# A change to a kernel

A Trainium2 kernel in raw Bass. Each change is traced through the code before it is run; then its result is given, and at the end why.

## The inputs

The reference program's inputs, by name, type and shape:

~~~text
x: float32 [16, 256, 512]
ctx_2048: float32 [16, 256, 512]
L0_attn_qkv_w: float32 [3072, 512]
L0_attn_qkv_b: float32 [3072]
L0_attn_out_w: float32 [512, 2048]
L0_attn_out_b: float32 [512]
L0_attn_sinks: float32 [32]
L0_xattn_ssm_kernel: float32 [32, 512]
L0_xattn_D: float32 [32]
L0_ffn_factors: float32 [8, 512, 512]
L0_ffn_bias: float32 [512]
~~~

## The kernel

This version passes the check below. Parts that the changes do not touch are left out, as marked.

~~~python
import math
from collections import namedtuple
from contextlib import ExitStack
import numpy as np
import concourse.bass as bass
from concourse import mybir
F32 = mybir.dt.float32
I32 = mybir.dt.int32
F32R = mybir.dt.float32r
ALU = mybir.AluOpType
ACT = mybir.ActivationFunctionType
AX = mybir.AxisListType
P = 128
B, T, D = 16, 256, 512
NT = T // P
KD = D // P
HD = 64
NKV, QM = 8, 4
NH = NKV * QM
GS = NKV // 2
NU = QM + 2
NO = GS * QM // 2
SM_SCALE = 1.0 / math.sqrt(HD)
MASKED = 1.0e30
EPS = 1e-5
SK = P + T
CH, CD = 32, 8
RANK = 8
NPAIR = CD * (CD + 1) // 2
BG = 8
NBG = B // BG
NY = BG * NPAIR
PADW = P + D
Programs = namedtuple("Programs", "sync tensor scalar gpsimd vector")
def rope_tables():
# ... lines 36 to 47 left out
    cos, sin = np.tile(cos.T, (GS, 1)), np.tile(sin.T, (GS, 1))
    key = np.stack([cos, -sin, sin], axis=1)
    return np.ascontiguousarray(np.stack([-SM_SCALE * key, key]).astype(np.float32))
def score_masks():
    q, k = np.arange(P)[:, None], np.arange(P)[None, :]
    later = np.where(k > q, MASKED, 0.0)
    return np.concatenate([later, np.zeros((P, P)), q > k, q <= k], axis=1).astype(np.float32)
def wait_apart(eng, passed, *waits):
    for s, v in waits:
        if not isinstance(v, int) or v > 0:
            eng.wait_ge(s, v)
    eng.sem_inc(passed, 1)
class Space:
    def __init__(self, nc, ctx):
# ... lines 62 to 68 left out
        ctx.enter_context(nc.sbuf_tensor("arena", [P, words], F32))
        self.base = nc.sbuf_base - 4 * words
        self.id_sb = ctx.enter_context(nc.sbuf_tensor("id_sb", [P, P], F32))
        self.queries = self.at("queries", self.big, B, KD, T)
        self.factors = self.at("factors", self.fsum, KD, D)
        self.banks = ctx.enter_context(nc.psum_tensor("banks", [P, 2 * KD, 512], F32))
    def at(self, name, first, *dims, dt=F32):
        return self.nc.alloc_sbuf_tensor_at(name, [P, *dims], dt, offset=self.base + 4 * first)
def attention_part(nc, ctx, space, conv, mix, x, wqkv, bqk, bv, wout, bout, sinks, rope, masks, ident, factors, ssm_pad,
                   dcoef, x1_dram, q2_dram, pad_dram, x1_stored, x1t_stored, qk_done, v_done, m_ready, sin_ready, v_ready,
                   qr_ready, masked, pt_masked, ot_lo, out_done, x1_ready, x1t_evac, f_in, tap_out):
    part_dram = nc.dram_tensor("x_part_rows", [B, T, D], F32).ap()
    xt_dram = nc.dram_tensor("xt_split", [B, 2, P, KD * T], F32).ap()
    def sb(name, shape, dt=F32):
        return ctx.enter_context(nc.sbuf_tensor(name, shape, dt))
    def sem(name):
        return ctx.enter_context(nc.semaphore(name))
    wh = space.at("wh", space.big, NU, KD, T, dt=F32R)
    wl = space.at("wl", space.big + NU * KD * T, NU, KD, T, dt=F32R)
    wol = space.at("wol", space.big + 2 * NU * KD * T, NO, D, dt=F32R)
    woh = space.at("woh", space.outer, NO, D, dt=F32R)
# ... lines 90 to 100 left out
    bqk_sb = sb("bqk_sb", [P, 2, QM + 1, 2])
    bo_sb = sb("bo_sb", [P, D])
    sink_sb = sb("sink_sb", [P, NH])
    mask_sb = sb("mask_sb", [P, 4 * P])
    x_in = sb("x_in", [P, NT, D])
    xn = sb("xn", [P, NT, D])
    stats = sb("stats", [P, NT, 6])
    mv = sb("mv", [P, NT, 2])
    veps = sb("veps", [P, NT])
    rstd = sb("rstd", [P, NT])
    mhalf = sb("mhalf", [P, NT])
    vv = sb("vv", [P, 2, NT, GS * HD])
    pr = sb("pr", [P, 4, 2, T])
    mx = sb("mx", [P, 4, 2 * NT])
    sk = sb("sk", [P, 4, 2 * NT])
    es = sb("es", [P, 4, 2 * NT])
    ac = sb("ac", [P, 4, 2 * NT])
    den = sb("den", [P, 4, 2 * NT])
    rden = sb("rden", [P, 4, 2 * NT])
    pT = sb("pT", [P, 2, 2, SK])
    xb = sb("xb", [P, NT, D])
    x1 = sb("x1", [P, NT, D])
    x1n = xn
    x1T = x_in[:].rearrange("p t d -> p (t d)").rearrange("p (c n) -> p c n", c=KD)
    st2 = sb("st2", [P, NT, 6])
    mv2 = sb("mv2", [P, NT, 2])
    ve2 = sb("ve2", [P, NT])
    rs2 = sb("rs2", [P, NT])
    tap0 = sb("tap0", [CH, 2])
    sP = space.banks[:, 0:GS]
    wP, pP, vP, oP = [space.banks[:, GS + i] for i in range(4)]
    def flat(a):
        return a.rearrange("p a n -> p (a n)")
    first_raw = [flat(x1[:]), flat(xb[:]), pr[:, 0:2].rearrange("p s a n -> p (s a n)"),
                 pr[:, 2:4].rearrange("p s a n -> p (s a n)")]
    second_raw = [flat(x_in[:]), flat(xn[:])]
    c_in = sem("c_in")
    id_in = sem("id_in")
    rope_in = sem("rope_in")
    mask_landed = sem("mask_landed")
    passed = sem("passed")
    raw_in = [sem(f"raw_in{i}") for i in range(4)]
    raw2_in = [sem(f"raw2_in{i}") for i in range(2)]
    hi_done = sem("hi_done")
    lo_done = sem("lo_done")
    tap_in = sem("tap_in")
    tap_added = sem("tap_added")
    x_landed = sem("x_landed")
    xb_landed = sem("xb_landed")
# ... lines 150 to 164 left out
    den_ready = sem("den_ready")
    rden_ready = sem("rden_ready")
# ... lines 167 to 171 left out
    xb_ready = sem("xb_ready")
# ... lines 173 to 177 left out
    NCONST = 4
    NM, HM = 2 * B // 2, B // 2
    NS = NU + NO // 2
    def wait(eng, s, value):
        if isinstance(value, int) and value <= 0:
            return
        eng.wait_ge(s, value)
    class Body:
        def __init__(self, m, sweep, number=None):
            self.m, self.sweep, self.number = m, sweep, number
            self.first = number == 0
            self.drain = number == NM
            self.joint = number == HM
        def here(self, p, lag):
            n = p - lag
            return not (self.first and n < 0) and not (self.drain and n >= 0)
        def window(self, p):
            return 2 * self.m + p // 4
    def bodies(body):
        for m in range(NM + 1):
            body(Body(m, 0 if m < HM else 1, m))
    def fresh(y, p):
        return y.sweep == 0 and not (y.number == HM - 1 and p >= 4)
    def x_after(y, p):
        return y.sweep == 0 and y.number != HM - 1
    def x_next(y, p, j):
        return p % 4 in (1, 2) and j == 0 and fresh(y, p)
    def late(y, lag, p):
        if y.number is None:
            return y.sweep == 1
        return 2 * y.number + p // 4 - lag >= B
    def x1_here(y, p, j):
        return p % 4 in (1, 2) and j == 0 and late(y, 3, p)
    UNIT_AT = {0: 0, 1: 1, 3: 2, 5: 3, 6: 4, 7: 5}
    V_UNIT = 4
    def unit_of(p, j):
        return UNIT_AT.get(2 * (p % 4) + j)
    def rope_index(n):
        return n if n < V_UNIT else n - 1
    RESIDUAL_AT = {3: 0, 7: 1}
    PARTS_AT = {1: [1], 2: [2, 3], 3: [4], 4: [5, 6], 5: [7], 7: [0]}
    def residual_tile(y, p, j):
        return None if y.first else RESIDUAL_AT.get(2 * (p % 4) + j)
    def parts_of(y, p, j):
        sl = 2 * (p % 4) + j
        if y.first and p < 7 or y.drain and p == 7 and j == 1:
            return []
        return PARTS_AT.get(sl, [])
    def split_now(y, p, j):
        k = 2 * p + j
        if y.first and k < NS - 2:
            return [(2 + k, 2 + k)]
        if y.number == HM - 1 and k in (9, 10, 12, 14, 15):
            n = (9, 10, 12, 14, 15).index(k)
            return [(NS + n, n)]
        if y.joint and k in (0, 13, 14, 15):
            n = NU - 1 if k == 0 else NU + k - 13
            return [(NS + n, n)]
        if y.number == HM + 1 and k == 0:
            return [(2 * NS - 1, NS - 1)]
        return []
    def placed(n, w, wo):
        if n < NU:
            return w[:, n].rearrange("p c n -> p (c n)")
        k = 2 * (n - NU)
        return wo[:, k:k + 2].rearrange("p c n -> p (c n)")
    def raw_of(i):
        if i < NS:
            b = i if i < 4 else i % 2
            return first_raw[b], raw_in[b], 16 * ((i + 2) // 2 - 1 if i >= 4 else 1)
        i -= NS
        return second_raw[i % 2], raw2_in[i % 2], 16 * (i // 2 + 1)
    def rows(a, b):
        return a[b].rearrange("(t p) d -> p t d", p=P)
    def sync(sp):
        def load_raw(i):
            gs, n = divmod(i, NS)
            dst, landed, _ = raw_of(i)
            if n < NU:
                sp.dma_start(dst.rearrange("p (c n) -> p c n", c=KD), wqkv[gs, n]).then_inc(landed, 16)
            else:
                sp.dma_start(dst.rearrange("p (c n) -> p c n", c=2), wout[gs, n - NU]).then_inc(landed, 16)
        sp.dma_start(x_in[:], rows(x, 0)).then_inc(x_landed, 16)
        load_raw(0)
# ... lines 262 to 269 left out
        load_raw(3)
        sp.wait_ge(lo_done, 1)
        load_raw(4)
        sp.dma_start(mask_sb[:], masks).then_inc(mask_landed, 16)
        sp.wait_ge(lo_done, 2)
        load_raw(5)
        sp.dma_start(sink_sb[:], sinks.partition_broadcast(P)).then_inc(c_in, 16)
        for s in range(2):
            sp.dma_start(bv_sb[:, s], bv[s].partition_broadcast(P)).then_inc(c_in, 16)
        sp.dma_start(bo_sb[:], bout.partition_broadcast(P)).then_inc(c_in, 16)
        def x_save(v, s):
            sp.wait_ge(xt_lo, 2 * v + 2)
            for part, t in enumerate((xTh, xTl)):
                sp.dma_start(xt_dram[v, part], t[:, s].rearrange("p c q -> p (c q)").bitcast(F32)).then_inc(xt_saved[s], 16)
        def x_reload(y, v, s):
            wait(sp, qk_done, (QM + 1) * (v - 1))
            wait(sp, v_done, v - 1)
            sp.wait_ge(xt_saved[s], 32 * HM)
            for part, t in enumerate((xTh, xTl)):
                sp.dma_start(t[:, s].rearrange("p c q -> p (c q)").bitcast(F32), xt_dram[v - B, part]).then_inc(xt_loaded[s], 16)
        def x_load(v):
            sp.wait_ge(xn_ready, 2 * v)
            sp.dma_start(x_in[:], rows(x, v)).then_inc(x_landed, 16)
        def first_body():
            x_save(0, 0)
            sp.wait_ge(lo_done, 5)
            load_raw(6)
            x_load(2)
            sp.wait_ge(lo_done, 6)
            load_raw(7)
            sp.wait_ge(lo_done, 7)
            load_raw(8)
            x_save(1, 1)
            sp.wait_ge(lo_done, 8)
            load_raw(9)
            sp.dma_start(tap0[:, 0:1], ssm_pad[:, P - 1:P], allow_slow_non_contiguous=True).then_inc(tap_in, 16)
            sp.dma_start(tap0[:, 1:2], dcoef).then_inc(tap_in, 16)
            sp.dma_start(pad_dram, ssm_pad).then_inc(tap_in, 16)
            sp.wait_ge(lo_done, NS)
            sp.dma_start(xb[:], rows(x, 0)).then_inc(xb_landed, 16)
            x_load(3)
            x_save(2, 0)
        def body(y):
            m = y.m
            if y.first:
                first_body()
                return
            if y.number == 1:
                sp.wait_ge(tap_added, 1)
                sp.wait_ge(tap_in, 48)
                sp.dma_start(pad_dram[:, P - 1:P], tap0[:, 0:1], allow_slow_non_contiguous=True).then_inc(tap_out, 16)
            if y.drain:
                conv.first_loads(sp)
            for a in range(2):
                w = 2 * m + a
                if fresh(y, 4 * a):
                    if y.number != HM - 1:
                        x_load(w + 2)
                    x_save(w + 1, 1 - a)
                elif not (y.drain or y.number == NM - 1 and a == 1):
                    x_reload(y, w + 1, 1 - a)
                if y.number == HM - 1 and a == 1:
                    sp.wait_ge(xt_done, 2 * B)
                    for n in range(NU):
                        wait(sp, lo_done, 0 if n < 2 else NS + n - 1)
                        load_raw(NS + n)
                if y.joint:
                    for n in (NU + 2 * a, NU + 2 * a + 1):
                        sp.wait_ge(lo_done, NS + n - 1)
                        load_raw(NS + n)
                if late(y, 3, 4 * a):
                    sp.wait_ge(x1t_evac, 2 * (w - 3 - B) + 2)
                    sp.dma_start(q2_dram[w - 3 - B], x1T).then_inc(x1t_stored, 16)
                r = w - 2
                old = late(y, 2, 4 * a)
                sp.wait_ge(x1_ready, 2 * r + 2)
                sp.dma_start(rows(x1_dram if old else part_dram, r - B if old else r), x1[:]).then_inc(x1_stored, 16)
                if not (y.drain and a == 1):
                    if late(y, 1, 4 * a):
                        sp.wait_ge(x1_stored, 16 * (r + 2 - B))
                        sp.dma_start(xb[:], rows(part_dram, r + 1 - B)).then_inc(xb_landed, 16)
                    else:
                        sp.dma_start(xb[:], rows(x, r + 1)).then_inc(xb_landed, 16)
        bodies(body)
        sp.wait_ge(x1t_evac, 2 * B)
        sp.dma_start(q2_dram[B - 1], x1T).then_inc(x1t_stored, 16)
    def tensor(pe):
        pe.wait_ge(id_in, 16)
        def x_transposes(v, t):
            pe.wait_ge(xn_ready, 2 * v + t + 1)
            wait(pe, m_ready, 0 if isinstance(v, int) and v == 0 else (QM + 1) * (v - 1) + 2 + t)
            wait(pe, xt_lo, 2 * v + t)
            for c in range(KD):
                last = pe.transpose(wP[:, c * P:(c + 1) * P], xn[:, t, c * P:(c + 1) * P], id_sb[:])
            last.then_inc(xt_done, 1)
        def x1_transposes(r, t, roped):
            n = 2 * (r - B) + t
            pe.wait_ge(x1n_ready, n + 1)
            pe.wait_ge(m_ready, roped)
            wait(pe, x1t_evac, n)
            for c in range(KD):
                last = pe.transpose(wP[:, c * P:(c + 1) * P], x1n[:, t, c * P:(c + 1) * P], id_sb[:])
            last.then_inc(x1t_done, 1)
        def unit_free(y, p, n):
# ... lines 374 to 376 left out
            elif n == 0:
                wait(pe, m_ready, (QM + 1) * v)
            else:
                pe.wait_ge(m_ready, (QM + 1) * v + n)
            if n in (2, 3):
                if fresh(y, p):
# ... lines 383 to 385 left out
        def unit(y, p, n):
            v = y.window(p)
            s = p // 4
            if n == 0:
                if y.sweep:
                    pe.wait_ge(xt_loaded[s], 32 * (y.m - HM + 1))
                else:
                    pe.wait_ge(xt_lo, 2 * v + 2)
            if (y.first or y.joint) and p < 4:
                pe.wait_ge(lo_done, NS * y.sweep + n + 1)
            unit_free(y, p, n)
            steps = [(wh, xTh), (wh, xTl), (wl, xTh)]
            if n == V_UNIT:
                for t in range(NT):
                    for c in range(KD):
                        for i, (w, a) in enumerate(steps):
                            last = pe.matmul(wP[:, t * T:(t + 1) * T], a[:, s, c, t * P:(t + 1) * P], w[:, n, c, :],
                                             start=(c == 0 and i == 0), stop=(c == KD - 1 and i == 2))
                last.then_inc(v_done, 1)
            else:
                for h in range(2):
                    for c in range(KD):
                        for i, (w, a) in enumerate(steps):
                            last = pe.matmul(wP[:, h * T:(h + 1) * T], w[:, n, c, h * P:(h + 1) * P], a[:, s, c, :],
                                             start=(c == 0 and i == 0), stop=(c == KD - 1 and i == 2))
                last.then_inc(qk_done, 1)
        def scores(y, p):
            v = y.window(p - 2)
            g = 8 * y.m + p - 2
            pe.wait_ge(qr_ready, (QM + 1) * v + (p - 2) % 4 + 2)
            wait(pe, masked, 2 * g)
            kslot = ((p - 2) // 4) % 2
            for t in range(NT):
                for h in range(2):
                    for r in range(GS):
                        rr = slice(r * 32, r * 32 + 32)
                        last = pe.matmul(sP[:, r, t * P:P + 2 * t * P], qT[rr, p % 2, h, t * P:(t + 1) * P],
                                         kT[rr, kslot, h, 0:(t + 1) * P], start=(h == 0), stop=(h == 1))
            last.then_inc(s_done, 1)
        def p_transposes(y, p, j):
            h = 16 * y.m + 2 * (p - 3) + j
            pe.wait_ge(pn_ready, h + 1)
            wait(pe, pt_masked, h)
            for a in range(2):
                for t in range(NT):
                    last = pe.transpose(pP[:, (2 * a + t) * P:(2 * a + t + 1) * P],
                                        pr[:, (2 * p + 2 + j) % 4, a, t * P:(t + 1) * P], id_sb[:])
            last.then_inc(pt_done, 1)
        def pv(y, u, j):
            h = 16 * y.m + 2 * u + j
            s = j % 2
            pe.wait_ge(pt_masked, h + 1)
            pe.wait_ge(v_ready, y.window(u) + 1)
            wait(pe, ot_lo, h)
            for k in range(NT):
                for a in range(2):
                    g = 2 * j + a
                    last = pe.matmul(vP[a * HD:(a + 1) * HD, k * P:T], vv[:, (u // 4) % 2, k, g * HD:(g + 1) * HD],
                                     pT[:, s, a, 2 * k * P:2 * P + k * P], start=(k == 0), stop=(k == 1))
            last.then_inc(pv_done, 1)
        def out_projection(y, p, s):
            back = 1 if s == 0 else 2
            v = y.window(p) - back
            o = (p // 4 - back) % 2
            t, k = divmod(s, 4)
            if t == 0:
                pe.wait_ge(ot_lo, 8 * v + 2 * k + 2)
            if y.number in (0, 1):
                pe.wait_ge(lo_done, NU + k + 1)
            if y.number in (HM, HM + 1):
                if 2 * y.number + p // 4 - back == B and t == 0:
                    pe.wait_ge(lo_done, NS + NU + k + 1)
            if k == 0:
                wait(pe, x1_ready, 2 * v + t)
            steps = [(oTh, woh), (oTl, woh), (oTh, wol)]
            for c in (2 * k, 2 * k + 1):
                for n, (a, w) in enumerate(steps):
                    last = pe.matmul(oP[:], a[:, o, c, t * P:(t + 1) * P], w[:, c, :],
                                     start=(c == 0 and n == 0), stop=(c == NO - 1 and n == 2))
            last.then_inc(out_done, 1)
        for t in range(NT):
            x_transposes(0, t)
        def body(y):
            for p in range(8):
                for j in range(2):
                    if y.here(p, 3):
                        p_transposes(y, p, j)
                    n = unit_of(p, j)
                    if n is not None and not y.drain:
                        unit(y, p, n)
                    if x_next(y, p, j):
                        x_transposes(y.window(p) + 1, p % 4 - 1)
                    elif x1_here(y, p, j):
                        x1_transposes(y.window(p) - 3, p % 4 - 1,
                                      (QM + 1) * 2 * B if y.drain else (QM + 1) * y.window(p) + 1 + p % 4)
                    if j == 0 and y.here(p, 2):
                        scores(y, p)
                    u, jj = (p - 4, 1) if j == 0 else (p - 3, 0)
                    if y.here(u, 0):
                        pv(y, u, jj)
                    for s in parts_of(y, p, j):
                        out_projection(y, p, s)
        bodies(body)
        conv.first_products(pe)
        for t in range(NT):
            x1_transposes(2 * B - 1, t, (QM + 1) * 2 * B)
    def scalar(act):
        def split_high(i, n):
            src, landed, count = raw_of(i)
            act.wait_ge(landed, count)
            if i >= NS and n < NU:
                if n == V_UNIT:
                    act.wait_ge(v_done, B)
                else:
                    act.wait_ge(qk_done, (QM + 1) * (B - 1) + rope_index(n) + 1)
            elif i >= NS:
                act.wait_ge(out_done, 8 * (B - 1) + 4 + n - NU + 1)
            act.copy(placed(n, wh, woh), src).then_inc(hi_done, 1)
        def x_high(v, s, t, saves):
            act.wait_ge(xt_done, 2 * v + t + 1)
            wait(act, qk_done, (QM + 1) * (v - 1))
            wait(act, v_done, v - 1)
            wait(act, xt_saved[s], 32 * saves)
            act.copy(xTh[:, s, :, t * P:(t + 1) * P], wP[:].rearrange("p (c n) -> p c n", c=KD)).then_inc(xt_hi, 1)
        def bent(y, p, i):
            v = y.window(p)
            s = (p // 4 + i) % 2
            act.wait_ge(qk_done, (QM + 1) * v + i + 1)
            wait(act, qr_ready, (QM + 1) * v + i - 1)
            for half in range(2):
                last = act.activation(m2[:, s, 1 - half], wP[:, half * T:(half + 1) * T], ACT.Identity,
                                      bias=bqk_sb[:, y.sweep, i, half:half + 1])
            last.then_inc(bent_ready, 1)
        def exps(y, p, j):
            h = 16 * y.m + 2 * (p - 2) + j
            s = (2 * p + j) % 4
            act.wait_ge(masked, h + 1)
            wait(act, den_ready, h - 3)
            for a in range(2):
                for t in range(NT):
                    cols = slice(t * P, (t + 1) * P)
                    i = 2 * a + t
                    act.activation(pr[:, s, a, cols], pr[:, s, a, cols], ACT.Exp, bias=mx[:, s, i:i + 1],
                                   scale=-1.0, accum_out=ac[:, s, i:i + 1])
            act.wait_ge(sk_ready, h + 1)
            act.activation(es[:, s, :], sk[:, s, :], ACT.Exp).then_inc(es_ready, 1)
        def p_evac(y, p, j):
            h = 16 * y.m + 2 * (p - 3) + j
            act.wait_ge(pt_done, h + 1)
            wait(act, pv_done, h - 1)
            act.copy(pT[:, j, :, 0:P], pP[:].rearrange("p (a k) -> p a k", a=2)[:, :, 0:P]).then_inc(pt_evac, 1)
        def o_high(y, u, j):
            h = 16 * y.m + 2 * u + j
            c = 2 * (u % 4) + j
            act.wait_ge(pv_done, h + 1)
            wait(act, out_done, 8 * (y.window(u) - 2) + 4 + c // 2 + 1)
            act.copy(oTh[:, (u // 4) % 2, c], vP[:, 0:T]).then_inc(ot_hi, 1)
        def x1_evac(r, t):
            n = 2 * (r - B) + t
            act.wait_ge(x1t_done, n + 1)
            wait(act, x1t_stored, 16 * (r - B))
            act.copy(x1T[:, :, t * P:(t + 1) * P], wP[:].rearrange("p (c n) -> p c n", c=KD)).then_inc(x1t_evac, 1)
        split_high(0, 0)
        x_high(0, 0, 0, 0)
        x_high(0, 0, 1, 0)
        split_high(1, 1)
        act.wait_ge(rope_in, 48)
        def body(y):
            for p in range(8):
                for j in range(2):
                    if y.here(p, 3):
                        p_evac(y, p, j)
                    n = unit_of(p, j)
                    if n is not None and n != V_UNIT and not y.drain:
                        bent(y, p, rope_index(n))
                    if x_next(y, p, j):
                        x_high(y.window(p) + 1, (p // 4 + 1) % 2, p % 4 - 1, y.m + p // 4)
                    elif x1_here(y, p, j):
                        x1_evac(y.window(p) - 3, p % 4 - 1)
                    u, jj = (p - 4, 1) if j == 0 else (p - 3, 0)
                    if y.here(u, 0):
                        o_high(y, u, jj)
                    if y.here(p, 2):
                        exps(y, p, j)
                    for i, n in split_now(y, p, j):
                        split_high(i, n)
                if y.drain and p == 4:
                    mix.factors_high(act)
                if y.drain and p in (6, 7):
                    conv.first_queries(act, p - 6)
        bodies(body)
        for t in range(NT):
            x1_evac(2 * B - 1, t)
    def gpsimd(pool):
        pool.memset(mhalf[:], -0.5).then_inc(mhalf_set, 1)
        pool.wait_ge(mhalf_set, 1)
        def power(src, dst, ready, done, n):
            pool.wait_ge(ready, n)
            pool.tensor_tensor(dst[:], src[:], mhalf[:], ALU.pow).then_inc(done, 1)
        def rotate(y, p, i):
            v = y.window(p)
            g = 4 * v + i - 1
            s = (p // 4 + i) % 2
            pool.wait_ge(bent_ready, (QM + 1) * v + i + 1)
            if y.first and p == 0 and i == 0:
                pool.wait_ge(rope_in, 48)
            pool.tensor_tensor(m2[:, s], m2[:, s], rope_sb[:, 1 if i == 0 else 0, 1:3], ALU.mult).then_inc(sin_ready, 1)
            pool.wait_ge(sin_ready, (QM + 1) * v + i + 1)
            pool.wait_ge(m_ready, (QM + 1) * v + i + 1)
            if i == 0:
                wait(pool, s_done, 4 * (v - 1))
                dst = kT[:, p // 4]
            else:
                wait(pool, s_done, g - 1)
                dst = qT[:, (i - 1) % 2]
            pool.tensor_tensor(dst, m1[:, s], m2[:, s], ALU.add).then_inc(qr_ready, 1)
        def sinks_shifted(y, p, j):
            h = 16 * y.m + 2 * (p - 2) + j
            s = (2 * p + j) % 4
            sweep = 0 if y.joint and p < 2 else y.sweep
            head = NH // 2 * sweep + GS * ((p - 2) % 4) + 2 * j
            pool.wait_ge(masked, h + 1)
            pool.tensor_tensor(sk[:, s, :].rearrange("p (a t) -> p a t", a=2), mx[:, s, :].rearrange("p (a t) -> p a t", a=2),
                               sink_sb[:, head:head + 2].unsqueeze(2).broadcast_to([P, 2, NT]), ALU.add).then_inc(sk_ready, 1)
        power(veps, rstd, ve_ready, rstd_ready, 1)
        def body(y):
            for p in range(8):
                for j in range(2):
                    n = unit_of(p, j)
                    if n is not None and n != V_UNIT and not y.drain:
                        rotate(y, p, rope_index(n))
                    if y.here(p, 2):
                        if y.first and p == 2 and j == 0:
                            pool.wait_ge(c_in, 16 * NCONST)
                        sinks_shifted(y, p, j)
                    if y.first and p == 0 and j == 0:
                        power(veps, rstd, ve_ready, rstd_ready, 2)
                    if p % 4 == 3 and j == 0 and x_after(y, p):
                        power(veps, rstd, ve_ready, rstd_ready, y.window(p) + 3)
                    if p % 4 == 0 and j == 0 and late(y, 3, p):
                        power(ve2, rs2, ve2_ready, rs2_ready, y.window(p) - 3 - B + 1)
                    if p % 4 == 1 and j == 0 and not y.first and not late(y, 2, p):
                        pool.wait_ge(xb_landed, 16 * (y.window(p) - 1))
                        for t in range(NT):
                            last = pool.tensor_tensor(xb[:, t, :], xb[:, t, :], bo_sb[:], ALU.add)
                        last.then_inc(xb_ready, 1)
                if y.number == 1:
                    if p > 0:
                        pool.wait_ge(f_in, 16 * p)
                        pool.dma_start(fsum[:], factors[p], accum_op=ALU.add, max_dma_last_dim=4 * D).then_inc(f_in, 16)
                    else:
                        pool.dma_start(fsum[:], factors[0]).then_inc(f_in, 16)
                if y.drain and p in (5, 6):
                    conv.first_pairs(pool, p - 5)
                if y.first and p == 7:
                    pool.wait_ge(tap_in, 48)
                    pool.tensor_tensor(tap0[:, 0:1], tap0[:, 0:1], tap0[:, 1:2], ALU.add).then_inc(tap_added, 1)
        bodies(body)
        power(ve2, rs2, ve2_ready, rs2_ready, B)
    def vector(dve):
        def layernorm_stats(src, st, t, chain):
            dve.bn_stats(st[:, t, :], src[:, t, :]).then_inc(chain, 1)
        def layernorm_spread(st, mvv, ve, chain, n, ready):
            wait_apart(dve, passed, (chain, 3 * n + 2))
            for t in range(NT):
                last = dve.bn_aggr(mvv[:, t, :], st[:, t, :])
            last.then_inc(chain, 1)
            dve.wait_ge(chain, 3 * n + 3)
            dve.tensor_scalar(ve[:], mvv[:, :, 1], EPS, None, ALU.add).then_inc(ready, 1)
        def layernorm_end(dst, src, mvv, rs, done, t):
            dve.tensor_scalar(dst[:, t, :], src[:, t, :], mvv[:, t, 0:1], rs[:, t:t + 1],
                              ALU.subtract, ALU.mult).then_inc(done, 1)
        def ln1_stats(v, t):
            if t == 0:
                dve.wait_ge(x_landed, 16 * v + 16)
            layernorm_stats(x_in, stats, t, ln_chain)
            if t == NT - 1:
                layernorm_spread(stats, mv, veps, ln_chain, v, ve_ready)
        def ln1_end(v, t):
            dve.wait_ge(rstd_ready, v + 1)
            wait(dve, xt_done, 2 * v - 1 + t)
            layernorm_end(xn, x_in, mv, rstd, xn_ready, t)
        def x_low(v, s, t):
            dve.wait_ge(xt_hi, 2 * v + t + 1)
            dve.tensor_tensor(xTl[:, s, :, t * P:(t + 1) * P], wP[:].rearrange("p (c n) -> p c n", c=KD),
                              xTh[:, s, :, t * P:(t + 1) * P].bitcast(F32), ALU.subtract).then_inc(xt_lo, 1)
        def split_low(i, n):
            src, _, _ = raw_of(i)
            dve.wait_ge(hi_done, i + 1)
            dve.tensor_tensor(placed(n, wl, wol), src, placed(n, wh, woh).bitcast(F32), ALU.subtract).then_inc(lo_done, 1)
        def turned(y, p, i):
            v = y.window(p)
            s = (p // 4 + i) % 2
            tab = rope_sb[:, 1 if i == 0 else 0]
            bias = bqk_sb[:, y.sweep, i]
            wait_apart(dve, passed, (bent_ready, (QM + 1) * v + i + 1), (qr_ready, (QM + 1) * v + i - 1))
            for half in range(2):
                last = dve.scalar_tensor_tensor(m1[:, s, half], wP[:, half * T:(half + 1) * T], bias[:, half:half + 1],
                                                tab[:, 0], ALU.add, ALU.mult)
            last.then_inc(m_ready, 1)
        def v_evac(y, p):
            v = y.window(p)
            dve.wait_ge(v_done, v + 1)
            wait(dve, pv_done, 8 * (v - 1))
            dve.tensor_tensor(vv[:, p // 4], wP[:].rearrange("p (t n) -> p t n", t=NT),
                              bv_sb[:, y.sweep].unsqueeze(1).broadcast_to([P, NT, GS * HD]), ALU.add).then_inc(v_ready, 1)
        def mask_min(y, p, j):
            h = 16 * y.m + 2 * (p - 2) + j
# ... lines 694 to 706 left out
        def divide(y, u, j):
            h = 16 * y.m + 2 * u + j
            s = (2 * u + j) % 4
            dve.wait_ge(es_ready, h + 1)
            dve.tensor_tensor(den[:, s], ac[:, s], es[:, s], ALU.add).then_inc(den_ready, 1)
            dve.wait_ge(den_ready, h + 1)
            dve.reciprocal(rden[:, s], den[:, s]).then_inc(rden_ready, 1)
            dve.wait_ge(rden_ready, h + 1)
            quarters = pr[:, s].rearrange("p a (t k) -> p (a t) k", t=NT)
            dve.tensor_tensor(quarters, quarters, rden[:, s].unsqueeze(2).broadcast_to([P, 2 * NT, P]), ALU.mult).then_inc(pn_ready, 1)
        def mask_transposed(y, p, j):
            h = 16 * y.m + 2 * (p - 3) + j
            dve.wait_ge(pt_evac, h + 1)
            wait(dve, pv_done, h - 1)
            src = pP[:].rearrange("p (a k) -> p a k", a=2)[:, :, P:2 * P]
            dve.tensor_tensor(pT[:, j, :, P:SK].rearrange("p a (u q) -> p a u q", u=2),
                              src.unsqueeze(2).broadcast_to([P, 2, 2, P]),
                              mask_sb[:, 2 * P:4 * P].rearrange("p (u q) -> p u q", u=2).unsqueeze(1).broadcast_to([P, 2, 2, P]),
                              ALU.mult).then_inc(pt_masked, 1)
        def o_low(y, u, j):
            h = 16 * y.m + 2 * u + j
            c = 2 * (u % 4) + j
            dve.wait_ge(ot_hi, h + 1)
            dve.tensor_tensor(oTl[:, (u // 4) % 2, c], vP[:, 0:T], oTh[:, (u // 4) % 2, c].bitcast(F32),
                              ALU.subtract).then_inc(ot_lo, 1)
        def residual(y, p, t):
            r = y.window(p) - 2
            old = late(y, 2, p)
            if old:
                dve.wait_ge(xb_landed, 16 * r + 16)
            else:
                dve.wait_ge(xb_ready, r + 1)
            dve.wait_ge(out_done, 8 * r + 4 * t + 4)
            wait(dve, x1_stored, 16 * r)
            dve.tensor_tensor(x1[:, t, :], oP[:], xb[:, t, :], ALU.add).then_inc(x1_ready, 1)
        def ln2_stats(r, t):
            dve.wait_ge(x1_ready, 2 * r + t + 1)
            layernorm_stats(x1, st2, t, ln2_chain)
            if t == NT - 1:
                layernorm_spread(st2, mv2, ve2, ln2_chain, r - B, ve2_ready)
        def ln2_end(r, t):
            dve.wait_ge(rs2_ready, r - B + 1)
            wait(dve, x1t_done, 2 * (r - B) - 1 + t)
            layernorm_end(x1n, x1, mv2, rs2, x1n_ready, t)
        dve.wait_ge(mhalf_set, 1)
        for t in range(NT):
            ln1_stats(0, t)
        for t in range(NT):
            ln1_end(0, t)
        split_low(0, 0)
        x_low(0, 0, 0)
        x_low(0, 0, 1)
        split_low(1, 1)
        dve.wait_ge(rope_in, 48)
        def body(y):
            for p in range(8):
                for j in range(2):
                    if residual_tile(y, p, j) is not None:
                        residual(y, p, residual_tile(y, p, j))
                    u, jj = (p - 3, 1) if j == 0 else (p - 2, 0)
                    if y.here(u, 0):
                        divide(y, u, jj)
                    if y.here(p, 3):
                        mask_transposed(y, p, j)
                    n = unit_of(p, j)
                    if n is not None and not y.drain:
                        if y.first and n == V_UNIT and p < 4:
                            dve.wait_ge(c_in, 16 * NCONST)
                        if n == V_UNIT:
                            v_evac(y, p)
                        else:
                            turned(y, p, rope_index(n))
                    if x_next(y, p, j):
                        x_low(y.window(p) + 1, (p // 4 + 1) % 2, p % 4 - 1)
                    if y.here(p, 2):
                        mask_min(y, p, j)
                    u, jj = (p - 4, 1) if j == 0 else (p - 3, 0)
                    if y.here(u, 0):
                        o_low(y, u, jj)
                    sl = 2 * (p % 4) + j
                    if sl in (4, 6) and x_after(y, p):
                        ln1_stats(y.window(p) + 2, (sl - 4) // 2)
                    if y.first and p == 0:
                        for t in range(NT):
                            if j == 0:
                                ln1_stats(1, t)
                            else:
                                ln1_end(1, t)
                    elif sl in (0, 1) and fresh(y, p):
                        ln1_end(y.window(p) + 1, sl)
                    if sl == 4 and late(y, 2, p):
                        ln2_stats(y.window(p) - 2, 0)
                    if sl == 0 and late(y, 3, p):
                        ln2_stats(y.window(p) - 3, 1)
                    if sl in (1, 2) and late(y, 3, p):
                        ln2_end(y.window(p) - 3, sl - 1)
                    for i, n in split_now(y, p, j):
                        split_low(i, n)
                if y.drain and p >= 4:
                    mix.factors_low(dve, p - 4)
        bodies(body)
        ln2_stats(2 * B - 1, 1)
        for t in range(NT):
            ln2_end(2 * B - 1, t)
    return Programs(sync, tensor, scalar, gpsimd, vector)
def conv_part(nc, ctx, space, ctx_in, pad_dram, q2_dram, x1t_stored, qk_done, v_done, m_ready, sin_ready, v_ready, qr_ready,
              masked, pt_masked, ot_lo, out_done, x1_ready, x1t_evac, tap_out, res_ready, res_placed):
    def sem(name):
        return ctx.enter_context(nc.semaphore(name))
    kk = space.at("kk", space.tables, 2, KD, 12, BG)
    tap = space.at("tap", space.tables + 2 * KD * 12 * BG, 2, D)
    kv = space.at("kv", space.moving, 2, KD, NY)
    qs = space.at("qs", space.moving + 2304, 2, KD, 12, BG)
    res = space.at("res", space.moving + 3072, 2, KD, CD * BG)
    terms = space.at("terms", space.moving + 5632, 2, KD, 5 * 8 * BG)
    big = space.queries
# ... lines 823 to 834 left out
    NCU = NBG * CH
    NQK, NV = 2 * B * (QM + 1), 2 * B
    def where(u):
        return u // CH, u % CH, u % 2
    def wait(eng, s, value):
        if value > 0:
            eng.wait_ge(s, value)
    def projected(eng):
        eng.wait_ge(qk_done, NQK)
        eng.wait_ge(v_done, NV)
    def load(sp, u):
        bg, h, s = where(u)
        wait(sp, kv_ready, u - 1)
        sp.dma_start(kk[:, s], ctx_in[bg, h]).then_inc(kk_landed[s], 16)
        wait(sp, conv_done, u - 1)
        sp.dma_start(tap[:, s], bass.AP(tensor=pad_dram.tensor, offset=h * PADW, ap=[[1, P], [1, D]]))\
          .then_inc(tap_landed[s], 16)
    def load_queries(sp, b):
        sp.wait_ge(x1t_stored, 16 * (b + 1))
        sp.dma_start(big[:, b], q2_dram[b]).then_inc(q_landed[b // BG], 16)
    def first_loads(sp):
        sp.wait_ge(tap_out, 16)
        sp.wait_ge(m_ready, NQK)
        sp.wait_ge(sin_ready, NQK)
        sp.wait_ge(v_ready, NV)
        load(sp, 0)
        load(sp, 1)
        projected(sp)
        for b in range(BG):
            load_queries(sp, b)
    def sync(sp):
        for u in range(2, NCU):
            load(sp, u)
            b = BG + u - 4
            if BG <= b < B:
                if u == 4:
                    sp.wait_ge(out_done, 8 * NV)
                load_queries(sp, b)
# ... lines 873 to 885 left out
    def first_pairs(pool, u):
        if u == 0:
            projected(pool)
        pairs(pool, u)
    def gpsimd(pool):
        for u in range(2, NCU):
            pairs(pool, u)
    def fetch(act, u):
        bg, h, s = where(u)
        wait_apart(act, conv_passed, (q_landed[bg], 16 * BG), (terms_ready, u - 1))
        mine = big[:, bg * BG:(bg + 1) * BG, :, :]
        act.copy(qs[:, s, :, 0:8, :], mine[:, :, :, h * CD:h * CD + 8].rearrange("p b c i -> p c i b"))
        act.copy(qs[:, s, :, 8:12, :], mine[:, :, :, h * CD:h * CD + 4].rearrange("p b c i -> p c i b")).then_inc(qs_ready, 1)
    def place(act, u):
        bg, h, s = where(u)
        wait_apart(act, conv_passed, (q_landed[bg], 16 * BG), (res_ready, u + 1))
        act.copy(big[:, bg * BG:(bg + 1) * BG, :, h * CD:h * CD + CD].rearrange("p b c i -> p c i b"),
                 res[:, s].rearrange("p c (i b) -> p c i b", i=CD)).then_inc(res_placed, 1)
    def first_queries(act, u):
        if u == 0:
            projected(act)
        fetch(act, u)
    def scalar(act):
        for u in range(NCU):
            if 1 <= u < NCU - 1:
                fetch(act, u + 1)
            place(act, u)
    def products(pe, u):
        s = u % 2
        pe.wait_ge(tap_landed[s], 16 * (u // 2 + 1))
        pe.wait_ge(kv_ready, u + 1)
        wait(pe, res_ready, u - 1)
        for d in range(KD):
            for c in range(d, KD):
                last = pe.matmul(y[:, s, c, 0:NY], tap[:, s, d * P:(d + 1) * P], kv[:, s, c - d, :],
                                 start=(d == 0), stop=(d == c))
        last.then_inc(conv_done, 1)
    def first_products(pe):
        pe.wait_ge(masked, 8 * NV)
        products(pe, 0)
    def tensor(pe):
        pe.wait_ge(x1t_evac, 2 * B)
        pe.wait_ge(pt_masked, 8 * NV)
        pe.wait_ge(ot_lo, 8 * NV)
        pe.wait_ge(x1_ready, 2 * NV)
        for u in range(1, NCU):
            products(pe, u)
    def vector(dve):
        n = CD * BG
        dve.wait_ge(qr_ready, NQK)
        for u in range(NCU):
# ... lines 937 to 943 left out
            row = [5 * n, KD]
            def at(first, *dims):
                return bass.AP(tensor=tt.tensor, offset=tt.offset + first, ap=[rows, row, *dims])
            dve.tensor_tensor(at(0, [n + BG, 4], [1, n]), yy[:, :, 0:4 * n].rearrange("p c (d n) -> p c d n", d=4),
# ... lines 948 to 957 left out
            dve.tensor_tensor(y[:, s, :, 0:3 * n], tt[:, :, 0:3 * n], y[:, s, :, NY:NY + 3 * n],
                              ALU.add).then_inc(three_added, 1)
            dve.wait_ge(three_added, u + 1)
            dve.tensor_tensor(tt[:, :, 0:2 * n], tt[:, :, 3 * n:5 * n], y[:, s, :, 0:2 * n],
                              ALU.add).then_inc(two_added, 1)
            dve.wait_ge(two_added, u + 1)
            dve.tensor_tensor(y[:, s, :, 3 * n:4 * n], tt[:, :, 0:n], y[:, s, :, 2 * n:3 * n],
                              ALU.add).then_inc(one_added, 1)
            dve.wait_ge(one_added, u + 1)
            wait(dve, res_placed, u - 1)
            dve.tensor_tensor(res[:, s], tt[:, :, n:2 * n], y[:, s, :, 3 * n:4 * n], ALU.add).then_inc(res_ready, 1)
    Conv = namedtuple("Conv", "first_loads first_pairs first_queries first_products sync tensor scalar gpsimd vector")
    return Conv(first_loads, first_pairs, first_queries, first_products, sync, tensor, scalar, gpsimd, vector)
def mix_part(nc, ctx, space, x1_dram, bias, out, x1_stored, out_done, qk_done, qr_ready, f_in, res_ready, res_placed):
    NV = B * NT
    def sb(name, shape):
        return ctx.enter_context(nc.sbuf_tensor(name, shape, F32))
    def sem(name):
        return ctx.enter_context(nc.semaphore(name))
# ... lines 977 to 1016 left out
    def wait(eng, s, value):
        if value > 0:
            eng.wait_ge(s, value)
    def has(v, lag):
        return 0 <= v - lag < NV
    def factors_high(act):
        act.wait_ge(f_in, 16 * RANK)
        act.wait_ge(qk_done, 2 * B * (QM + 1))
        act.wait_ge(qr_ready, 2 * B * (QM + 1))
        for c in range(KD):
            act.copy(fh[:, c], fsum[:, c]).then_inc(f_hi, 1)
    def factors_low(dve, c):
        dve.wait_ge(f_hi, c + 1)
        dve.tensor_tensor(fl[:, c], fsum[:, c], fh[:, c].bitcast(F32), ALU.subtract).then_inc(f_lo, 1)
    def sync(sp):
        sp.wait_ge(x1_stored, 16 * 2 * B)
        sp.wait_ge(out_done, 8 * 2 * B)
        for b in range(B):
            wait(sp, x2_ready, 2 * b - 2)
            sp.dma_start(xr[:, b % 2], x1_dram[b].rearrange("(t p) d -> p t d", p=P)).then_inc(xr_landed[b % 2], 16)
            if b == 0:
                sp.dma_start(bias3[:], bias.partition_broadcast(P)).then_inc(bias_in, 16)
    def scalar(act):
        def evac(v, t):
            act.wait_ge(n_done, v + 1)
            wait(act, f_done, v - 1)
            act.copy(nTh[:, t], nP[t].rearrange("p (c n) -> p c n", c=KD)).then_inc(n_hi, 1)
        def normalise(v, t):
            act.wait_ge(shift3_ready, v + 1)
            wait(act, n_done, v - 1)
            act.activation(xn3[:, t], x2[:, t], ACT.Identity, bias=shift3[:, t:t + 1],
                           scale=rs3[:, t:t + 1]).then_inc(xn3_ready, 1)
        def store(v, t):
            act.wait_ge(fin_ready, v + 1)
            act.dma_start(rows[v], fin[:, t]).then_inc(stored[t], 16)
# ... lines 1052 to 1062 left out
    def gpsimd(pool):
        pool.memset(mhalf3[:], -0.5).then_inc(half_set, 1)
        pool.wait_ge(half_set, 1)
        pool.wait_ge(bias_in, 16)
        for v in range(NV):
            t = v % 2
            pool.wait_ge(ve3_ready, v + 1)
            pool.tensor_tensor(rs3[:, t:t + 1], ve3[:, t:t + 1], mhalf3[:, t:t + 1], ALU.pow).then_inc(rs3_ready, 1)
            pool.wait_ge(rs3_ready, v + 1)
            pool.tensor_tensor(shift3[:, t:t + 1], nmean3[:, t:t + 1], rs3[:, t:t + 1], ALU.mult).then_inc(shift3_ready, 1)
            wait(pool, fin_ready, v - 3)
            pool.tensor_tensor(x2b[:, v % 4], x2[:, t], bias3[:], ALU.add).then_inc(x2b_ready, 1)
# ... lines 1075 to 1129 left out
def decoder_layer(nc, x, ctxt, wqkv, bqk, bv, wout, bout, sinks, ssm_pad, dcoef, factors, bias, rope, masks, ident, out):
    x1_dram = nc.dram_tensor("x1_rows", [B, T, D], F32).ap()
    q2_dram = nc.dram_tensor("q2_cols", [B, P, KD, T], F32).ap()
    pad_dram = nc.dram_tensor("padded_taps", [CH, PADW], F32).ap()
    with ExitStack() as ctx:
        def sem(name):
            return ctx.enter_context(nc.semaphore(name))
        space = Space(nc, ctx)
# ... lines 1138 to 1164 left out
        def _(sp):
            attention.sync(sp)
            conv.sync(sp)
            mix.sync(sp)
        @block.tensor
        def _(pe):
            attention.tensor(pe)
            conv.tensor(pe)
            mix.tensor(pe)
        @block.scalar
        def _(act):
            attention.scalar(act)
            conv.scalar(act)
            mix.scalar(act)
        @block.gpsimd
        def _(pool):
            attention.gpsimd(pool)
            conv.gpsimd(pool)
            mix.gpsimd(pool)
        @block.vector
        def _(dve):
            attention.vector(dve)
            conv.vector(dve)
            mix.vector(dve)
# ... lines 1189 to 1192 left out
    def turned(v):
        return v.reshape((2, GS, -1, 2, HD // 2) + v.shape[1:]).swapaxes(1, 2).swapaxes(2, 3)
    def halves(q, k):
        return np.concatenate([turned(k), turned(q)], axis=1)
# ... lines 1197 to 1222 left out
def kernel(**inputs):
    import concourse.bacc as bacc
    from concourse.bass_utils import run_bass_kernel_spmd
    nc = bacc.Bacc("TRN2", target_bir_lowering=False, num_devices=1)
    arrays = layout(inputs)
    args = {name: nc.dram_tensor(f"in_{name}", a.shape, mybir.dt.from_np(a.dtype), kind="ExternalInput").ap()
            for name, a in arrays.items()}
    out = nc.dram_tensor("out_rows", [B, T, D], F32, kind="ExternalOutput").ap()
    decoder_layer(nc, out=out, **args)
    r = run_bass_kernel_spmd(nc, [{f"in_{name}": a for name, a in arrays.items()}], core_ids=[0])
    return r.results[0]["out_rows"]
~~~

## The check

Each version is built for the chip and then run in the instruction-level simulator with its race detector on. The run must end, and the outputs must be finite and agree with the reference within bounds. A version can fail by a data race, a semaphore race, a deadlock, NaN or inf, wrong values, a read of memory that it has not written, or a refusal by the build. The simulator fills memory that was never written with NaN and refuses most reads of bytes that still belong to an earlier tile.

## Change 1, to the kernel above

~~~diff
--- before.py
+++ after.py
@@ -116,7 +116,6 @@
     es = sb("es", [P, 4, 2 * NT])
     ac = sb("ac", [P, 4, 2 * NT])
     den = sb("den", [P, 4, 2 * NT])
-    rden = sb("rden", [P, 4, 2 * NT])
     pT = sb("pT", [P, 2, 2, SK])
     xb = sb("xb", [P, NT, D])
     x1 = sb("x1", [P, NT, D])
@@ -128,6 +127,7 @@
     rs2 = sb("rs2", [P, NT])
     tap0 = sb("tap0", [CH, 2])
     sP = space.banks[:, 0:GS]
+    rden = space.banks[:, 0:GS, 3 * P:3 * P + 2 * NT]
     wP, pP, vP, oP = [space.banks[:, GS + i] for i in range(4)]
     def flat(a):
         return a.rearrange("p a n -> p (a n)")
~~~

### Trace

1. Hunk 1 drops the SBUF tensor `rden` (`[P, 4, 2 * NT]`, 64 bytes per partition). Hunk 2 binds `rden = space.banks[:, 0:GS, 3 * P:3 * P + 2 * NT]`: PSUM banks 0 to 3, fp32 columns 384 to 387, slot s in bank s. No semaphore, wait or loop changes.

2. Are shape and operand legal? `GS` = 4, so the view is [128, 4, 4], the shape of the old tensor. `dve.reciprocal(rden[:, s], den[:, s])` writes four fp32 words to PSUM from SBUF. The multiply takes `quarters` from SBUF and `rden[:, s]` from PSUM, one PSUM tensor input, within the VectorE limit on the PSUM page of the Trainium skill. Bytes 1536 to 1551 of a 2048-byte bank are in range. Only DVE touches the name, so GpSimd's lack of a PSUM port does not matter.

3. Do other writers hit those bytes? `scores` writes `sP[:, r, t * P:P + 2 * t * P]`: columns 0:128 for t=0 and 128:384 for t=1. Columns 384:388 are untouched. `start=(h == 0)` clears bits of the bank, not data, so a stored reciprocal survives. Within `divide`, reciprocal precedes the multiply through `dve.wait_ge(rden_ready, h + 1)`. No stale or unwritten read follows.

4. The bytes are disjoint, but the banks are shared: `scores` loops `r in range(GS)` and so writes all of banks 0 to 3. The Trainium skill's PSUM page states that two engines on one bank and quadrant at once collide even at disjoint columns. Question: is each `divide` ordered against each `scores`?

5. Half j=0. At slot (p, 1) DVE runs `divide(y, p-2, 0)` and then `mask_min(y, p, 1)`. The next scores, at p+1, has g = 8m+p-1 and waits `masked` >= 2g, which includes that `mask_min`. DVE's queue is FIFO, and the reciprocal is explicitly waited for. The scores before it are covered through mask_min and exps of the same head. This half looks ordered on the printed waits, though mask_min's body is left out.

6. Half j=1. At slot (p, 0) DVE runs `divide(y, p-3, 1)`, h = 16m+2(p-3)+1. PE at slot (p, 0) runs `scores(y, p)`, g = 8m+p-2, waiting `masked` >= 16m+2p-4. That count is met by `mask_min(y, p-1, 1)`, the last in slot (p-1, 1), before this divide. First trip: m=0, p=3, g=1, `masked` >= 2; divide has h=1, s=1, waiting `es_ready` >= 2 from ACT. ACT's exps for h=1 itself follows `masked` >= 2, so PE may start scores for g=1 while exps runs and while DVE then writes bank 1.

7. Could another PE wait close it? `qr_ready` >= 3 for g=1 needs rotate i=2, fed by `turned` at slot 3, p=1. `p_transposes(y, 3, 0)` waits `pn_ready` >= 1, only h=0. The V unit at p=3, j=0 follows `unit_free`, partly left out; the printed branch `m_ready` >= 5v+4 would need `turned` i=3 at slot 5, p=2, also before the divide. None needs `rden_ready` or `pn_ready` of h=1.

8. Middle trip: m=5, p=4. `p_transposes` waits `pn_ready` >= 83 (h=82); unit 0 waits `m_ready` >= 5v, a `turned` at (3, 1); scores g=42 waits `masked` >= 84. The divide at slot (4, 0) is h=83, s=3. DVE's writes and reads of bank 3 are again open against PE's writes. `pt_masked` >= 82 is also earlier.

9. In the other direction DVE does not wait for `s_done` of the new group before this divide: `mask_min(y, p, 0)` comes later in the same slot. The accesses are therefore unordered both ways.

10. Last trip: `conv.first_products` waits `masked` >= 8*NV = 256 and writes `y[:, 0, c, 0:NY]`. The definition of `y` is left out, so its banks are not claimed. The final divide, h=255, is likewise not gated by that wait.

11. Space shrinks in SBUF by 64 bytes and PSUM gains no new allocation. No semaphore, wait or loop changed, so no new deadlock or semaphore race arises.

12. Weighing: values, legality and bytes hold. The fault is PE `scores(y, p)` beside DVE reciprocal and multiply of `divide(y, p-3, 1)` in one bank, with no ordering semaphore, from p=3 of the first body and on every later group. The forecast is a PSUM bank conflict reported by the race detector.

Verdict before the run: it fails with a data race (chance of passing: 7 in 100).

### Result

The version failed with a data race.

~~~text
PsumBankConflict: PSUM bank conflict (core 0): DVE WRITE(banks) and the earlier PE WRITE(banks) both use PSUM bank 1, partitions 0-31, and nothing orders them: the earlier instruction is PE instruction #170 and engine DVE is only synchronized with PE instructions through #128.
Prior Instruction I-959 :  PE Matmult out=[dt.float32@banks_set+640:[[4096, 128], [1, 256]]] in=[dt.float32@kT_78_set+33024:[[1024, 32], [1, 256]], dt.float32@qT_77_set+33664:[[1024, 32], [1, 128]]] start_tensor_calc=False stop_tensor_calc=True tile_size=(32, 128) tile_position=(32, 0) 
Current Instruction I-22637 : DVE Reciprocal wait:S[den_ready]>=2 out=[dt.float32@banks_set+896:[[4096, 128], [1, 4]]] in=[dt.float32@den_set+4:[[16, 128], [1, 4]]]  update:S[rden_ready]++1
~~~

## Trying a fix

Step 6 found this: the reciprocal under `den_ready` >= 2 is head 1, slot 1, writing bank 1 column 384. The PE write at offset 640 is `scores` of group 1, `masked` >= 2. That `scores` must wait for `divide` of head 2g-1, hence `pn_ready` >= 2g.

~~~diff
--- before.py
+++ after.py
@@ -415,4 +415,5 @@
             pe.wait_ge(qr_ready, (QM + 1) * v + (p - 2) % 4 + 2)
             wait(pe, masked, 2 * g)
+            wait(pe, pn_ready, 2 * g)
             kslot = ((p - 2) // 4) % 2
             for t in range(NT):
~~~

The wait puts every earlier divide before the next scores; the reverse direction likely rests on mask_min waiting for s_done. At slot (p, 0) the divide comes first on DVE and needs only ACT's slot (p-1, 1), so no cycle appears. p_transposes already waits pn_ready 256 before conv.first_products. The count matches p_transposes(y, p, 1). What remains is the left-out lines and PSUM written-bit handling of the stored reciprocals; a pass is likely. Chance of passing: 86 in 100.

The patched version passed the check.

The pass confirms that `wait(pe, pn_ready, 2 * g)` orders the pair and makes no deadlock in the check; the patched version was not run on a chip. It cures the fault, keeps `rden` in PSUM, and gives up the overlap of those scores with the previous head's `divide`. "needs only ACT's slot" leaves out Pool: `exps` there waits for `sk_ready`. The reverse direction rests on a guess at `mask_min`'s left-out lines.

## Why change 1 failed

The rule is the one on the PSUM page of the Trainium skill: two engines may not use one bank and quadrant unordered, even at disjoint columns. Before the change `rden` was in SBUF and only DVE touched it, so no `masked` count had to cover the reciprocal or the multiply. A chip would be harmed if the two overlap: the page reports `PSUM_COLLISION` and says that a colliding VectorE write is mostly dropped.

The trace in hindsight. The forecast was right, and step 6 decided it. One aside there is wrong without bearing on the verdict: `mask_min(y, p-1, 1)` is not the last DVE work in slot (p-1, 1), since `o_low`, the layernorm calls and `split_low` can come after it; it still precedes the divide. Step 10's "likewise not gated by that wait" is true of the `masked` wait but raises no further fault: PE has already waited for `pn_ready` >= 256 in `p_transposes` of the drain body, before `conv.first_products`. The first result settles step 7's doubt about the partly left-out `unit_free` for this pair, since the detector finds no order. Steps 5 and 9 rest on the left-out body of `mask_min`. The pass of the patched version agrees with step 5's ordered half but does not test it apart, because the new wait also covers that half's divides against later scores. Step 8's later groups are not in the failing run's message; the patched version ran through them with the wait in place.

To carry over. When a small buffer moves into unused columns of a PSUM bank, check every other engine's access to that bank in the same quadrants, whatever its columns, for a semaphore order against the new reads and writes; here the `masked` wait was met before `divide` ran.
